# A change to a kernel

A Trainium2 kernel in raw Bass. Each change is traced through the code before it is run; then its result is given, and at the end why.

## The inputs

The reference program's inputs, by name, type and shape:

~~~text
x: float32 [32, 128, 512]
itok_B_0_7: int32 [32]
itok_B_0_8: int32 [32]
condB_tauraws: float32 [32]
cond_256: float32 [32, 128]
condB_bn2: float32 [32]
cond_1024: float32 [32, 512]
condB_zX: float32 [32]
condB_zY: float32 [32]
condB_zR: float32 [32]
L0_cond_weight: float32 [8, 512, 512]
L0_cond_bias: float32 [8, 512]
L1_cond_W1: float32 [10, 512, 128]
L1_cond_b1: float32 [10, 128]
L1_cond_W2: float32 [10, 128, 512]
L1_cond_b2: float32 [10, 512]
L1_cond_gamma: float32 [10, 512]
L1_cond_beta: float32 [10, 512]
L2_cond_tau_ctx: float32 []
L2_cond_Wg: float32 [512, 1024]
L2_cond_bg: float32 [512]
L2_cond_Wn1: float32 [128, 512]
L2_cond_bn1: float32 [128]
L2_cond_Wsoma: float32 [512, 512]
L2_cond_bsoma: float32 [512]
L2_cond_Wtemp: float32 [512, 512]
L2_cond_btemp: float32 [512]
L2_cond_Wout: float32 [512, 512]
L2_cond_gamma: float32 [512]
L2_cond_beta: float32 [512]
~~~

## The kernel

This version passes the check below. Parts that the changes do not touch are left out, as marked.

~~~python
import concourse.bass as bass
from concourse import mybir
from contextlib import ExitStack
def cond_resid_kernel(nc, x, subject, language, tau, wn2, bn2, blend, zx, zy, zr, l0_w, l0_b,
                      l1_w1, l1_b1, l1_w2, l1_b2, l1_gamma, l1_beta, tau_ctx, wg, bg, wn1, bn1,
                      wsoma, bsoma, wtemp, btemp, wout, l2_gamma, l2_beta, out):
    f32, f32r, bf16, i32 = mybir.dt.float32, mybir.dt.float32r, mybir.dt.bfloat16, mybir.dt.int32
    ALU, ACT, AX = mybir.AluOpType, mybir.ActivationFunctionType, mybir.AxisListType
    P = 128
    NB, T, C = x.shape
    NS = l0_w.shape[0]
    NL, _, H1 = l1_w1.shape
    D = tau.shape[0]
    HN = wn1.shape[1]
    CC = C // P
    Q = 8
    NK = T // Q
    KG = P // D
    NG = NK // KG
    QUAD = 32
    EPS = 1e-5
    W_TILES = [(0,), (1, 7), (2, 6), (3, 5), (4,)]
    NW = len(W_TILES)
    assert T == P and D == QUAD and C == 512 and H1 == P and HN == P and NL <= QUAD and NS <= QUAD
    with ExitStack() as ctx:
        def sb(name, shape, dt=f32):
            return ctx.enter_context(nc.sbuf_tensor(name, shape, dt))
        def sem(name):
            return ctx.enter_context(nc.semaphore(name))
# ... lines 30 to 39 left out
        PART_ROW = (0, 2 * QUAD, 3 * QUAD)
        TB = {}
        at = 0
# ... lines 43 to 48 left out
        def table(name):
            o, w = TB[name]
            return tables[:, o:o + w]
# ... lines 52 to 82 left out
        def buf(name):
            o, w = plan[name]
            return work[:, o:o + w]
# ... lines 86 to 101 left out
        def scratch(width, dt=f32):
            v = work[:, prep[0]:prep[0] + width]
            prep[0] += width
            assert prep[0] <= plan["small"][0]
            return v.bitcast(dt) if dt is not f32 else v
        raw = scratch(3 * CC * C).rearrange("p (s a c) -> p s a c", s=3, a=CC)
        lnat, lnat2 = scratch(D + 2), scratch(D + 2)
        zraw = scratch(3 * NB).rearrange("p (z b) -> p z b", z=3)
        idr = scratch(2 * NB, i32).rearrange("p (z b) -> p z b", z=2)
        idf = scratch(2 * NB).rearrange("p (z b) -> p z b", z=2)
        wn1_raw, wn2_raw, bl_raw = scratch(CC * HN).rearrange("p (a h) -> p a h", a=CC), scratch(D), scratch(C)
        e_decay = scratch(NK * D, i32).rearrange("p (k d) -> p k d", k=NK)
        e_spread = scratch(Q * KG, i32).rearrange("p (k q) -> p k q", q=Q)
        e_spread_f = scratch(Q * KG).rearrange("p (k q) -> p k q", q=Q)
        e_j, e_p = scratch(Q, i32), scratch(1, i32)
        e_j_f, p_f, alpha_j, alpha_ctx = scratch(Q), scratch(1), scratch(Q), scratch(1)
        bl_m = scratch(CC)
        bl_t = scratch(CC * D).rearrange("p (a d) -> p a d", a=CC)
        bl_rep = scratch(CC * KG * D).rearrange("p (a r d) -> p a r d", a=CC, r=KG)
        vtmp = scratch(2 * C).rearrange("p (s c) -> p s c", s=2)
        x2h = sb("x2h", [P, 2, C], f32r)
        ctxh = sb("ctxh", [P, 2, C], f32r)
        temph = sb("temph", [P, 2, C], f32r)
        sgh = ctxh
        gh = temph
        amath = sb("amath", [P, 2, C], f32r)
        ms = sb("ms", [P, T], f32r)
        msh = sb("msh", [P, T], f32r)
        bank = [ctx.enter_context(nc.psum_tensor(f"bank{i}", [P, C], f32)) for i in range(8)]
        B_XG, B_C, B_A1, B_MOD, B_WG, B_R0, B_A2, B_R1 = bank
        h1_ps, h1T_ps, mt_ps, mn_ps = (B_MOD[:, 0:HN], B_MOD[:, P:2 * P], B_MOD[:, 2 * P:3 * P],
                                       B_MOD[:, 3 * P:4 * P])
        ring = [B_R0, B_R1]
        state_bank = [B_R0, B_R1, B_WG, B_R0]
        ident_ready = sem("ident_ready")
        raw_loaded = [sem(f"raw_loaded_{n}") for n in ("wg_x", "wg_ctx", "wsoma", "wtemp", "wout")]
        wn1_loaded = sem("wn1_loaded")
        hi_made = sem("hi_made")
        lo_made = sem("lo_made")
        lo_made_pool = sem("lo_made_pool")
        wn1_hi = sem("wn1_hi")
        const_loaded = sem("const_loaded")
        const2_loaded = sem("const2_loaded")
        ids_loaded = sem("ids_loaded")
        rows_zeroed = sem("rows_zeroed")
        rows_loaded = sem("rows_loaded")
        iota_ready = sem("iota_ready")
        pool_done = sem("pool_done")
        dchain = sem("dve_step_done")
        achain = sem("act_step_done")
        lna_ready = sem("lna_ready")
        expo_ready = sem("expo_ready")
        raw_decay = sem("raw_decay")
        blend_turned = sem("blend_turned")
        blend_soft = sem("blend_soft")
        blend_back = sem("blend_back")
        blend_shift = sem("blend_shift")
        blend_exp = sem("blend_exp")
        blend_copied = sem("blend_copied")
        vj_full = sem("vj_full")
        vj_hi = sem("vj_hi")
        vj_lo = sem("vj_lo")
        tables_ready = sem("tables_ready")
        hot_ready = sem("hot_ready")
        zt_ready = sem("zt_ready")
        S = {n: sem(n) for n in ("x_loaded", "w0_loaded", "w1_loaded", "w2_loaded", "gamma_loaded", "beta_loaded",
                                 "out_stored")}
        names = """subj_set lang_set zb_set mix_set
            xT_turned xT_ready l0_done x1_ready x1T_turned x1T_ready h_done h_ready hT_turned hT_ready
            l1_done y_ready st1_ready mv1_ready ve1_ready rs1_ready nm1_ready n1_ready
            ng1_ready xb_ready x2_ready x2T_turned ctx_ready x2hi_ready x2lo_ready ctxhi_ready ctxlo_ready
            h1_done h1_ready h1T_turned h1T_ready mod_done mt_ready m_ready msh_ready ms_ready mn_turned
            amat_ready wg_done tg_ready g_ready gT_turned gT_ready w_done p_ready acc_ready soma_done
            soma_ready state_done u_ready spread_done tn_ready tn_turned temp_ready x2b_ready gate_done gate_ready sg_ready
            temphi_ready templo_ready sgTlo_ready ghi_ready glo_ready amathi_ready amatlo_ready
            sgT_turned sgT_ready out_done st2_ready mv2_ready ve2_ready rs2_ready nm2_ready n2_ready
            ng2_ready x3_ready sq_ready nb_ready nbe_ready lap_done lap_ready fin_ready""".split()
        S.update({n: sem(n) for n in names})
        def transfers(b, par):
            return 8 * b + 16 - 8 * par
        def live(b):
            return not isinstance(b, int) or 0 <= b < NB
        def past(b, n):
            return not isinstance(b, int) or b >= n
        def first(i):
            return isinstance(i, int) and i == -2
        def steps(engine, step):
            for i in (-2, -1, 0, 1):
                step(i, i % 2)
            with engine.Fori(2, NB - 3, 2) as i:
                step(i, 0)
                step(i + 1, 1)
            for i in (NB - 2, NB - 1):
                step(i, i % 2)
        MATRICES = [(wg[0:C], wg_r[:, :, 0:CC], 1.0), (wg[C:2 * C], wg_r[:, :, CC:2 * CC], 1.0),
                    (wsoma, wsoma_r, 1.0), (wtemp, wtemp_r, 1.0), (wout, wout_r, 0.5)]
        BY_POOL = 3
        N_CONST = 8
        N_CONST2 = 5
        N_POOL = 6 + 4 + 3
        ACC_AT = {j: n for n, j in enumerate(j for js in W_TILES for j in js if j)}
        block = ctx.enter_context(nc.Block())
        @block.sync
        def _(sp):
            with nc.allow_non_contiguous_dma(reason="small constant rows and columns"):
                def load_matrix(n):
                    if n >= 3:
                        sp.wait_ge(hi_made, CC * (n - 2))
                        sp.wait_ge(lo_made, CC * (n - 2))
                    sp.dma_start(raw[:, n % 3], MATRICES[n][0].rearrange("(a p) c -> p a c", p=P)).then_inc(raw_loaded[n], 16)
                sp.dma_start(ids_sb[0:1, 0, :], subject.rearrange("(a b) -> a b", a=1)).then_inc(ids_loaded, 16)
                sp.dma_start(ids_sb[0:1, 1, :], language.rearrange("(a b) -> a b", a=1)).then_inc(ids_loaded, 16)
                load_matrix(0)
                load_matrix(1)
                for dst, src in ((idr[:, 0], subject), (idr[:, 1], language), (zraw[:, 0], zx), (zraw[:, 1], zy), (zraw[:, 2], zr)):
                    sp.dma_start(dst, src.partition_broadcast(P)).then_inc(const2_loaded, 16)
                sp.dma_start(wn1_raw, wn1.rearrange("(a p) h -> p a h", p=P)).then_inc(wn1_loaded, 16)
                load_matrix(2)
                load_matrix(3)
                load_matrix(4)
                sp.wait_ge(ids_loaded, 2 * 16)
                def load_row(b):
                    s_id = sp.value_load(ids_sb[0:1, 0, bass.ds(b, 1)], min_val=0, max_val=NS - 1)
                    l_id = sp.value_load(ids_sb[0:1, 1, bass.ds(b, 1)], min_val=0, max_val=NL - 1)
                    if past(b, 1):
                        sp.wait_ge(S["l0_done"], b)
                    sp.dma_start(w0_t[:, :, :], l0_w[bass.ds(s_id, 1)].rearrange("s (a p) c -> p (s a) c", p=P)).then_inc(S["w0_loaded"], 16)
                    if past(b, 1):
                        sp.wait_ge(S["x1_ready"], b)
                    sp.dma_start(x_sb, x[bass.ds(b, 1)].rearrange("a t c -> (a t) c")).then_inc(S["x_loaded"], 16)
                    if past(b, 1):
                        sp.wait_ge(S["h_done"], b)
                    sp.dma_start(w1_t[:, :, :], l1_w1[bass.ds(l_id, 1)].rearrange("l (a p) h -> p (l a) h", p=P)).then_inc(S["w1_loaded"], 16)
                    if past(b, 1):
                        sp.wait_ge(S["l1_done"], b)
                    sp.dma_start(w2_t[:, :], l1_w2[bass.ds(l_id, 1)].rearrange("l h c -> (l h) c")).then_inc(S["w2_loaded"], 16)
                    if past(b, 1):
                        sp.wait_ge(S["ng1_ready"], b)
                    sp.dma_start(gamma_t[:, :], l1_gamma[bass.ds(l_id, 1)].rearrange("l c -> (l c)").partition_broadcast(P)).then_inc(S["gamma_loaded"], 16)
                    if past(b, 1):
                        sp.wait_ge(S["x2_ready"], b)
                    elif isinstance(b, int) and b == 0:
                        sp.wait_ge(tables_ready, 1)
                    sp.dma_start(xb, l1_beta[bass.ds(l_id, 1)].rearrange("l c -> (l c)").partition_broadcast(P)).then_inc(S["beta_loaded"], 16)
                def store_row(b):
                    sp.wait_ge(S["fin_ready"], b + 1)
                    sp.dma_start(out[bass.ds(b, 1)].rearrange("a t c -> (a t) c"), fin).then_inc(S["out_stored"], 16)
                def step(i, par):
                    if live(i + 2):
                        load_row(i + 2)
                    if live(i - 1):
                        store_row(i - 1)
                steps(sp, step)
                store_row(NB - 1)
                sp.wait_ge(S["out_stored"], 16 * NB)
        @block.gpsimd
        def _(pool):
            g_ = nc.gpsimd
            g_.memset(ident[:, :], 0.0).then_inc(pool_done, 1)
            pool.wait_ge(pool_done, 1)
            g_.affine_select(out=ident[:, :], in_=ident[:, :], compare_op=ALU.not_equal, fill=1.0, base=0,
                             pattern=[[-1, P]], channel_multiplier=1).then_inc(ident_ready, 1)
            with nc.allow_non_contiguous_dma(reason="small constant rows and columns"):
                def one(dst, src):
                    pool.dma_start(dst, src).then_inc(const_loaded, 16)
                one(bl_raw[0:D, :], blend)
                one(lnat[:, 0:D], tau.partition_broadcast(P))
                one(lnat[:, D + 1:D + 2], tau_ctx.partition_broadcast(P))
                one(wn2_raw, wn2)
                for dst, src in ((lnat[:, D:D + 1], tau), (bn2_c[:, :], bn2)):
                    one(dst, src.partition_broadcast(KG).rearrange("k (d a) -> k d a", a=1))
                one(gamma2[:, :], l2_gamma.partition_broadcast(P))
                one(beta2[:, :], l2_beta.partition_broadcast(P))
            g_.iota(e_decay, pattern=[[Q, NK], [0, D]], base=-1, channel_multiplier=-1).then_inc(iota_ready, 1)
            g_.iota(e_spread, pattern=[[0, KG], [1, Q]], base=1, channel_multiplier=0).then_inc(iota_ready, 1)
            g_.iota(e_j, pattern=[[1, Q]], base=0, channel_multiplier=0).then_inc(iota_ready, 1)
            g_.iota(e_p, pattern=[[0, 1]], base=0, channel_multiplier=1).then_inc(iota_ready, 1)
            g_.memset(ones[:, :], 1.0).then_inc(pool_done, 1)
            for n, value in enumerate((-0.5, EPS, -1.0)):
                g_.memset(scal[:, n:n + 1], value).then_inc(pool_done, 1)
            g_.memset(neigh[:, :], 0.0).then_inc(pool_done, 1)
            n_done = 6
            for cols, base, fill in ((slice(0, P), 1, 1.0), (slice(0, P), -1, 1.0), (slice(0, 1), -1, 2.0),
                                     (slice(P - 1, P), 2 - P, 2.0)):
                width = cols.stop - cols.start
                pool.wait_ge(pool_done, n_done)
                g_.affine_select(out=neigh[:, cols], in_=neigh[:, cols], compare_op=ALU.not_equal, fill=fill,
                                 base=base, pattern=[[-1, width]], channel_multiplier=1).then_inc(pool_done, 1)
                n_done += 1
            def late_constants():
                pool.wait_ge(raw_decay, 2)
                g_.affine_select(out=decay[:, :, :], in_=decay[:, :, :], compare_op=ALU.is_ge, fill=0.0, base=-1,
                                 pattern=[[Q, NK], [0, D]], channel_multiplier=-1).then_inc(pool_done, 1)
                g_.affine_select(out=spread[:, :, :], in_=spread[:, :, :], compare_op=ALU.is_ge, fill=0.0, base=0,
                                 pattern=[[-D, KG], [0, Q]], channel_multiplier=1).then_inc(pool_done, 1)
                pool.wait_ge(pool_done, N_POOL - 1)
                g_.affine_select(out=spread[:, :, :], in_=spread[:, :, :], compare_op=ALU.is_ge, fill=0.0, base=D - 1,
                                 pattern=[[D, KG], [0, Q]], channel_multiplier=-1).then_inc(pool_done, 1)
                pool.wait_ge(pool_done, N_POOL)
                pool.wait_ge(S["lang_set"], 1)
                for j in range(Q):
                    pool.wait_ge(vj_hi, j + 1)
                    g_.tensor_tensor(vj[P // 2:P, j], vtmp[P // 2:P, j % 2], vj[P // 2:P, j].bitcast(f32), ALU.subtract).then_inc(vj_lo, 1)
                pool.wait_ge(vj_lo, Q)
                for a in range(CC):
                    parts = MATRICES[BY_POOL][1]
                    pool.wait_ge(hi_made, CC * BY_POOL + a + 1)
                    g_.tensor_tensor(parts[:, 1, a], raw[:, BY_POOL % 3, a], parts[:, 0, a].bitcast(f32), ALU.subtract).then_inc(lo_made_pool, 1)
            pool.wait_ge(pool_done, n_done)
            assert n_done == N_POOL - 3
            pool.wait_ge(tables_ready, 1)
            def add_terms(B, w):
                pool.wait_ge(S["p_ready"], NW * B + w + 1)
                at_ = 0
                for j in W_TILES[w]:
                    n = NK * (Q - j)
                    dst = pj[:, 0].rearrange("p (a t) -> p a t", a=CC)[:, :, NK * j:T]
                    src = pj[:, 1 + w % 2, at_:at_ + CC * n].rearrange("p (a t) -> p a t", a=CC)
                    if ACC_AT[j] or past(B, 1):
                        pool.wait_ge(S["acc_ready"], (Q - 1) * B + ACC_AT[j])
                    g_.tensor_tensor(dst, dst, src, ALU.add).then_inc(S["acc_ready"], 1)
                    at_ += CC * n
            def rstd(par_mv, par_rs, n, b):
                pool.wait_ge(S[f"mv{n}_ready"], b + 1)
                if past(b, 1):
                    pool.wait_ge(S[f"n{n}_ready"], b)
                g_.tensor_tensor(par_rs[:, 0:1], par_mv[:, 1:2], scal[:, 1:2], ALU.add)
                g_.tensor_tensor(par_rs[:, 2:3], par_mv[:, 0:1], scal[:, 2:3], ALU.mult).then_inc(S[f"ve{n}_ready"], 1)
                pool.wait_ge(S[f"ve{n}_ready"], b + 1)
                g_.tensor_tensor(par_rs[:, 1:2], par_rs[:, 0:1], scal[:, 0:1], ALU.pow).then_inc(S[f"rs{n}_ready"], 1)
                pool.wait_ge(S[f"rs{n}_ready"], b + 1)
                g_.tensor_tensor(par_rs[:, 2:3], par_rs[:, 2:3], par_rs[:, 1:2], ALU.mult).then_inc(S[f"nm{n}_ready"], 1)
            def step(i, par):
                A, B, Cr = i + 2, i + 1, i
                if live(A):
                    if past(A, 1):
                        pool.wait_ge(S["l0_done"], A)
                    g_.tensor_copy(subj_rows[:, :], subj_hot[:, bass.ds(A, 1)].to_broadcast([P, T])).then_inc(S["subj_set"], 1)
                    if past(A, 1):
                        pool.wait_ge(S["l1_done"], A)
                    g_.tensor_copy(lang_rows[:, :], lang_hot[:, bass.ds(A, 1)].to_broadcast([P, T])).then_inc(S["lang_set"], 1)
                if first(i):
                    late_constants()
                if live(B):
                    pool.wait_ge(S["x2_ready"], B + 1)
                    if past(B, 2):
                        pool.wait_ge(S["x3_ready"], B - 1)
                    g_.tensor_tensor(x2b[:, 1 - par], x2, beta2[:, :], ALU.add).then_inc(S["x2b_ready"], 1)
                    pool.wait_ge(S["ctxhi_ready"], B + 1)
                    g_.tensor_tensor(ctxh[:, 1], ctxT, ctxh[:, 0].bitcast(f32), ALU.subtract).then_inc(S["ctxlo_ready"], 1)
                if live(Cr):
                    if past(Cr, 2):
                        pool.wait_ge(S["fin_ready"], Cr - 1)
                    g_.tensor_copy(zb[:, par], zt[:, bass.ds(Cr, 1), :].rearrange("p a z -> p (a z)")).then_inc(S["zb_set"], 1)
                    pool.wait_ge(S["zb_set"], Cr + 1)
                    if past(Cr, 1):
                        pool.wait_ge(S["lap_done"], Cr)
                    g_.tensor_tensor(mixt, neigh[:, :], zb[:, par, 1:2].to_broadcast([P, P]), ALU.mult).then_inc(S["mix_set"], 1)
                    g_.tensor_tensor(mixi, ident[:, :], zb[:, par, 0:1].to_broadcast([P, P]), ALU.mult).then_inc(S["mix_set"], 1)
                    pool.wait_ge(S["mix_set"], 3 * Cr + 2)
                    g_.tensor_tensor(mix, mixt, mixi, ALU.add).then_inc(S["mix_set"], 1)
                if live(B):
                    pool.wait_ge(S["ghi_ready"], B + 1)
                    g_.tensor_tensor(gh[:, 1], g, gh[:, 0].bitcast(f32), ALU.subtract).then_inc(S["glo_ready"], 1)
                    for w in range(1, NW - 1):
                        add_terms(B, w)
                if live(A):
                    pool.wait_ge(S["beta_loaded"], 16 * (A + 1))
                    pool.wait_ge(S["x1_ready"], A + 1)
                    g_.tensor_tensor(xb, xb, x1, ALU.add).then_inc(S["xb_ready"], 1)
                if live(Cr):
                    rstd(mv_c, rs_c, 2, Cr)
                if live(A):
                    rstd(mv_a, rs_a, 1, A)
                if live(Cr):
                    pool.wait_ge(S["n2_ready"], Cr + 1)
                    g_.tensor_tensor(x3, x3, gamma2[:, :], ALU.mult).then_inc(S["ng2_ready"], 1)
                    pool.wait_ge(S["ng2_ready"], Cr + 1)
                    g_.tensor_tensor(x3, x3, x2b[:, par], ALU.add).then_inc(S["x3_ready"], 1)
                    pool.wait_ge(S["x3_ready"], Cr + 1)
                    if past(Cr, 1):
                        pool.wait_ge(S["lap_ready"], Cr)
                    g_.tensor_tensor(nb[:, 1:C - 1], x3[:, 0:C - 2], x3[:, 2:C], ALU.add).then_inc(S["nb_ready"], 1)
                    g_.tensor_tensor(nb[:, 0:C:C - 1], x3[:, 1:C - 1:C - 3], x3[:, 1:C - 1:C - 3], ALU.add).then_inc(S["nbe_ready"], 1)
                if live(B):
                    add_terms(B, NW - 1)
            steps(pool, step)
        @block.scalar
        def _(act):
            a_ = nc.scalar
            with nc.allow_non_contiguous_dma(reason="small constant rows"):
                act.wait_ge(rows_zeroed, 1)
                for name, src in (("b0", l0_b), ("b1", l1_b1), ("b2", l1_b2), ("bg", bg), ("bsoma", bsoma),
                                  ("btemp", btemp), ("bn1", bn1)):
                    o, w = TB[name]
                    if len(src.shape) == 1:
                        src = src.rearrange("(a c) -> a c", a=1)
                    act.dma_start(work[0:src.shape[0], o:o + w], src).then_inc(rows_loaded, 16)
            def hi_parts(n):
                act.wait_ge(raw_loaded[n], 16)
                _, parts, factor = MATRICES[n]
                for a in range(CC):
                    a_.activation(parts[:, 0, a], raw[:, n % 3, a], ACT.Copy, scale=factor).then_inc(hi_made, 1)
            hi_parts(0)
            hi_parts(1)
            act.wait_ge(wn1_loaded, 16)
            a_.activation(wn1_r[:, 0], wn1_raw, ACT.Copy).then_inc(wn1_hi, 1)
            hi_parts(2)
            act.wait_ge(const_loaded, N_CONST * 16)
            a_.activation(wn2_t[:, :].rearrange("p (r d) -> p r d", r=KG), wn2_raw.unsqueeze(1).to_broadcast([P, KG, D]), ACT.Copy).then_inc(wn1_hi, 1)
            a_.activation(lnat2, lnat, ACT.Abs).then_inc(achain, 1)
            act.wait_ge(achain, 1)
            a_.activation(lnat2, lnat2, ACT.Exp, scale=-1.0).then_inc(achain, 1)
            act.wait_ge(achain, 2)
            a_.activation(lnat2, lnat2, ACT.Ln, bias=1.0).then_inc(achain, 1)
            hi_parts(3)
            act.wait_ge(blend_shift, 1)
            a_.activation(bl_t, bl_t, ACT.Exp).then_inc(blend_exp, 1)
            act.wait_ge(expo_ready, 1)
            a_.activation(decay[:, :, :], decay[:, :, :], ACT.Exp).then_inc(raw_decay, 1)
            a_.activation(spread[:, :, :], e_spread_f, ACT.Exp, scale=lnat[:, D:D + 1]).then_inc(raw_decay, 1)
            a_.activation(alpha_j, e_j_f, ACT.Exp, scale=lnat[:, D:D + 1]).then_inc(achain, 1)
            a_.activation(alpha_ctx, lnat[:, D + 1:D + 2], ACT.Exp).then_inc(achain, 1)
            act.wait_ge(tables_ready, 1)
            def late_constants(half):
                if half == 0:
                    hi_parts(4)
                for j in range(Q // 2 * half, Q // 2 * (half + 1)):
                    act.wait_ge(vj_full, j + 1)
                    a_.activation(vj[:, j], vtmp[:, j % 2], ACT.Copy).then_inc(vj_hi, 1)
            def step(i, par):
                A, B, Cr = i + 2, i + 1, i
                if live(B):
                    act.wait_ge(S["ctx_ready"], B + 1)
                    if past(B, 1):
                        act.wait_ge(S["wg_done"], B)
                    a_.activation(ctxh[:, 0], ctxT, ACT.Copy).then_inc(S["ctxhi_ready"], 1)
                if live(B):
                    act.wait_ge(S["h1_done"], B + 1)
                    if past(B, 1):
                        act.wait_ge(S["h1T_turned"], B)
                    a_.activation(h1, h1_ps, ACT.Gelu).then_inc(S["h1_ready"], 1)
                if live(Cr):
                    act.wait_ge(S["temp_ready"], Cr + 1)
                    act.wait_ge(S["state_done"], NG * (Cr + 1))
                    a_.activation(temph[:, 0], tempT, ACT.Copy).then_inc(S["temphi_ready"], 1)
                    act.wait_ge(S["gate_done"], Cr + 1)
                    act.wait_ge(S["templo_ready"], Cr + 1)
                    a_.activation(sg, B_C[:, :], ACT.Tanh, scale=0.5).then_inc(S["gate_ready"], 1)
                if live(B):
                    act.wait_ge(S["h1T_turned"], B + 1)
                    if past(B, 1):
                        act.wait_ge(S["mod_done"], B)
                    a_.activation(h1T, h1T_ps, ACT.Copy).then_inc(S["h1T_ready"], 1)
                if live(A):
                    act.wait_ge(S["xT_turned"], A + 1)
                    if past(A, 1):
                        act.wait_ge(S["h_done"], A)
                    if past(A, 2):
                        act.wait_ge(S["tn_turned"], A - 1)
                    a_.activation(actT, B_A1[:, :], ACT.Copy).then_inc(S["xT_ready"], 1)
                if live(B):
                    act.wait_ge(S["mod_done"], B + 1)
                    if past(B, 1):
                        act.wait_ge(S["m_ready"], B)
                    a_.activation(mt, mt_ps, ACT.Tanh, bias=bn2_c[:, :], scale=0.5).then_inc(S["mt_ready"], 1)
                    act.wait_ge(S["wg_done"], B + 1)
                    if past(B, 1):
                        act.wait_ge(S["glo_ready"], B)
                        act.wait_ge(S["gT_turned"], B)
                    a_.activation(g, B_WG[:, :], ACT.Tanh, scale=0.5).then_inc(S["tg_ready"], 1)
                if live(Cr):
                    act.wait_ge(S["sgT_turned"], Cr + 1)
                    if past(Cr, 1):
                        act.wait_ge(S["out_done"], Cr)
                    a_.activation(sgh[:, 0], B_C[:, :], ACT.Copy).then_inc(S["sgT_ready"], 1)
                if live(B):
                    act.wait_ge(S["gT_turned"], B + 1)
                    if past(B, 1):
                        act.wait_ge(S["p_ready"], NW * B)
                    a_.activation(gT.rearrange("p (a q k) -> p a q k", a=CC, q=Q),
                                  B_XG[:, :].rearrange("p (a k q) -> p a q k", a=CC, q=Q), ACT.Copy).then_inc(S["gT_ready"], 1)
                    act.wait_ge(S["amat_ready"], B + 1)
                    if past(B, 1):
                        act.wait_ge(S["state_done"], NG * B)
                        act.wait_ge(S["gate_done"], B)
                    a_.activation(amath[:, 0], amat, ACT.Copy).then_inc(S["amathi_ready"], 1)
                    act.wait_ge(S["g_ready"], B + 1)
                    a_.activation(gh[:, 0], g, ACT.Copy).then_inc(S["ghi_ready"], 1)
                if first(i):
                    late_constants(0)
                if live(A):
                    act.wait_ge(S["x1T_turned"], A + 1)
                    act.wait_ge(S["l0_done"], A + 1)
                    a_.activation(actT, B_A1[:, :], ACT.Copy).then_inc(S["x1T_ready"], 1)
                    act.wait_ge(S["h_done"], A + 1)
                    if past(A, 1):
                        act.wait_ge(S["hT_turned"], A)
                    a_.activation(h, B_A1[:, 0:H1], ACT.Relu).then_inc(S["h_ready"], 1)
                if live(A):
                    act.wait_ge(S["hT_turned"], A + 1)
                    if past(A, 1):
                        act.wait_ge(S["l1_done"], A)
                    a_.activation(hT, B_A1[:, H1:2 * H1], ACT.Copy).then_inc(S["hT_ready"], 1)
                if first(i):
                    late_constants(1)
                if live(Cr):
                    act.wait_ge(S["nm2_ready"], Cr + 1)
                    act.wait_ge(S["out_done"], Cr + 1)
                    if past(Cr, 1):
                        act.wait_ge(S["sq_ready"], Cr)
                        act.wait_ge(S["nbe_ready"], Cr)
                        act.wait_ge(S["nb_ready"], Cr)
                        act.wait_ge(S["lap_done"], Cr)
                    a_.activation(x3, B_C[:, :], ACT.Identity, scale=rs_c[:, 1:2], bias=rs_c[:, 2:3]).then_inc(S["n2_ready"], 1)
                if live(A):
                    act.wait_ge(S["nm1_ready"], A + 1)
                    if past(A, 1):
                        act.wait_ge(S["x2_ready"], A)
                    a_.activation(n1, y, ACT.Identity, scale=rs_a[:, 1:2], bias=rs_a[:, 2:3]).then_inc(S["n1_ready"], 1)
                if live(B):
                    act.wait_ge(S["soma_done"], B + 1)
                    if past(B, 1):
                        act.wait_ge(S["sg_ready"], B)
                    a_.activation(soma, B_MOD[:, :], ACT.Gelu).then_inc(S["soma_ready"], 1)
                if live(A):
                    act.wait_ge(S["x2T_turned"], A + 1)
                    if past(A, 1):
                        act.wait_ge(S["soma_done"], A)
                    a_.activation(x2h[:, 0], B_XG[:, :], ACT.Copy).then_inc(S["x2hi_ready"], 1)
                if live(B):
                    act.wait_ge(S["spread_done"], NG * (B + 1))
                    if live(A):
                        act.wait_ge(S["h_done"], A + 1)
                    if past(B, 1):
                        act.wait_ge(S["tn_turned"], B)
                    a_.activation(tn, B_WG[:, :], ACT.Copy).then_inc(S["tn_ready"], 1)
                if live(Cr):
                    act.wait_ge(S["x3_ready"], Cr + 1)
                    if past(Cr, 1):
                        act.wait_ge(S["fin_ready"], Cr)
                    a_.activation(sq, x3, ACT.Square).then_inc(S["sq_ready"], 1)
            steps(act, step)
        @block.vector
        def _(dve):
# ... lines 547 to 549 left out
            def link(ins):
                ins.then_inc(dchain, 1)
                done[0] += 1
                dve.wait_ge(dchain, done[0])
            def lo_parts(n):
                _, parts, factor = MATRICES[n]
                for a in range(CC):
                    dve.wait_ge(hi_made, CC * n + a + 1)
                    v_.scalar_tensor_tensor(parts[:, 1, a], raw[:, n % 3, a], factor, parts[:, 0, a].bitcast(f32),
                                            ALU.mult, ALU.subtract).then_inc(lo_made, 1)
            for r in range(KG):
                link(v_.memset(lo_rows[r * D:(r + 1) * D, :], float(r % 2)))
# ... lines 562 to 565 left out
            for part in range(3):
                rows = slice(PART_ROW[part], PART_ROW[part] + QUAD)
                if part:
                    before = slice(PART_ROW[part - 1], PART_ROW[part - 1] + QUAD)
                    link(v_.tensor_tensor(work[rows, 0:n_table], work[before, 0:n_table], tables[before, :], ALU.subtract))
                link(v_.tensor_copy(tables[rows, :], work[rows, 0:n_table]))
            dve.wait_ge(wn1_hi, 1)
            link(v_.tensor_tensor(wn1_r[:, 1], wn1_raw, wn1_r[:, 0].bitcast(f32), ALU.subtract))
            dve.wait_ge(const2_loaded, N_CONST2 * 16)
            dve.wait_ge(const_loaded, N_CONST * 16)
# ... lines 576 to 590 left out
            link(v_.tensor_reduce(out=bl_m, in_=bl_ps, op=ALU.max, axis=AX.X))
            v_.tensor_tensor(bl_t, bl_ps, bl_m.unsqueeze(2).to_broadcast([P, CC, D]), ALU.subtract).then_inc(blend_shift, 1)
            dve.wait_ge(blend_exp, 1)
            link(v_.tensor_reduce(out=bl_m, in_=bl_t, op=ALU.add, axis=AX.X))
# ... lines 595 to 614 left out
            def late_constants(half):
                for j in ((0, 1, 2, 3), (4, 5, 6, 7))[half]:
                    if j >= 2:
                        dve.wait_ge(vj_lo, j - 1)
                    v_.tensor_scalar(vtmp[:, j % 2], blend_n[:, :], alpha_j[:, j:j + 1], None, ALU.mult).then_inc(vj_full, 1)
                    if j == 3:
                        lo_parts(2)
                if half:
                    lo_parts(4)
            def stats(src, st, n, b):
                v_.bn_stats(st, src).then_inc(S[f"st{n}_ready"], 1)
                dve.wait_ge(S[f"st{n}_ready"], b + 1)
                if past(b, 1):
                    dve.wait_ge(S[f"nm{n}_ready"], b)
            def aggregate(st, mv, n):
                v_.bn_aggr(mv, st).then_inc(S[f"mv{n}_ready"], 1)
            def states_blend(B, s_):
                dve.wait_ge(S["state_done"], NG * B + s_ + 1)
                if past(B, 1) and s_ == 0:
                    dve.wait_ge(S["spread_done"], NG * B)
                v_.tensor_tensor(u[:, s_], state_bank[s_][:, :], blend_n[:, :], ALU.mult).then_inc(S["u_ready"], 1)
# ... lines 636 to 653 left out
            def step(i, par):
                A, B, Cr = i + 2, i + 1, i
                if live(Cr):
# ... lines 657 to 663 left out
                    dve.wait_ge(S["temphi_ready"], Cr + 1)
                    v_.tensor_tensor(temph[:, 1], tempT, temph[:, 0].bitcast(f32), ALU.subtract).then_inc(S["templo_ready"], 1)
                    dve.wait_ge(S["gate_ready"], Cr + 1)
                    dve.wait_ge(S["soma_ready"], Cr + 1)
                    v_.scalar_tensor_tensor(sg, sg, 1.0, soma, ALU.add, ALU.mult).then_inc(S["sg_ready"], 1)
                if live(B):
# ... lines 670 to 674 left out
                    v_.tensor_tensor(ms[:, :].rearrange("p (q k) -> p q k", q=Q), m.rearrange("p (k q) -> p q k", q=Q),
                                     msh[:, :].bitcast(f32).rearrange("p (k q) -> p q k", q=Q), ALU.subtract).then_inc(S["ms_ready"], 1)
                    dve.wait_ge(S["tg_ready"], B + 1)
                    v_.scalar_tensor_tensor(g, g, 1.0, x2, ALU.add, ALU.mult).then_inc(S["g_ready"], 1)
                if live(Cr):
                    dve.wait_ge(S["sgT_ready"], Cr + 1)
                    v_.tensor_tensor(sgh[:, 1], B_C[:, :], sgh[:, 0].bitcast(f32), ALU.subtract).then_inc(S["sgTlo_ready"], 1)
                if live(B):
                    dve.wait_ge(S["mn_turned"], B + 1)
# ... lines 684 to 687 left out
                if live(B):
                    dve.wait_ge(S["gT_ready"], B + 1)
                    chunk_terms(B, 0)
                    dve.wait_ge(S["amathi_ready"], B + 1)
                    v_.tensor_tensor(amath[:, 1], amat, amath[:, 0].bitcast(f32), ALU.subtract).then_inc(S["amatlo_ready"], 1)
                    chunk_terms(B, 1)
                if first(i):
# ... lines 695 to 700 left out
                    v_.tensor_tensor(x1, B_A2[:, :], x_sb, ALU.add).then_inc(S["x1_ready"], 1)
# ... lines 702 to 726 left out
                if first(i):
                    dve.wait_ge(pool_done, N_POOL)
                    dve.wait_ge(vj_lo, Q)
                    dve.wait_ge(lo_made, CC * 4)
                    dve.wait_ge(lo_made_pool, CC)
                    dve.wait_ge(wn1_hi, 2)
                if live(A):
# ... lines 734 to 745 left out
                if live(A):
                    dve.wait_ge(S["x2hi_ready"], A + 1)
                    v_.tensor_tensor(x2h[:, 1], B_XG[:, :], x2h[:, 0].bitcast(f32), ALU.subtract).then_inc(S["x2lo_ready"], 1)
                    if past(A, 1):
                        dve.wait_ge(S["ctxlo_ready"], A)
# ... lines 751 to 767 left out
            def turn(dst, src, n=CC):
                for a in range(n):
                    ins = nc.tensor.transpose(dst[:, a * P:(a + 1) * P], src[:, a * P:(a + 1) * P], ident[:, :])
                return ins
            def whole(dst, lhs, rhs, blocks=range(CC), start=False):
                for a in blocks:
                    ins = mm(dst, lhs[:, a * P:(a + 1) * P], rhs[:, a], start=(start and a == 0), stop=(a == CC - 1))
                return ins
            def split_hi(dst, lhs, rhs, first=0, blocks=range(CC), start=False):
                for a in blocks:
                    for part in range(2):
                        ins = mm(dst, lhs[0][:, a * P:(a + 1) * P], rhs[:, part, first + a],
                                 start=(start and a + part == 0), stop=False)
                return ins
            def split_lo(dst, lhs, rhs, first=0, blocks=range(CC), stop=False):
                for a in blocks:
                    ins = mm(dst, lhs[1][:, a * P:(a + 1) * P], rhs[:, 0, first + a], start=False, stop=(stop and a == CC - 1))
                return ins
            def split(dst, lhs, rhs, first=0, blocks=range(CC), stop=False):
                split_hi(dst, lhs, rhs, first, blocks)
                return split_lo(dst, lhs, rhs, first, blocks, stop)
# ... lines 789 to 817 left out
            def state(B, s_):
                if s_ < 2:
                    pe.wait_ge(S["p_ready"], NW * B + NW - 1 + s_)
                elif s_ == 2:
                    pe.wait_ge(S["tg_ready"], B + 1)
                else:
                    pe.wait_ge(S["u_ready"], NG * B + 1)
                for a_part, g_part in ((0, 0), (0, 1), (1, 0)):
                    ins = mm(state_bank[s_][:, :], amath[:, a_part, s_ * P:(s_ + 1) * P], gh[:, g_part],
                             start=(a_part + g_part == 0), stop=(a_part == 1))
                ins.then_inc(S["state_done"], 1)
            def soma_part(B, blocks):
                if blocks[0] == 0:
                    mm(B_MOD[:, :], ones[:, :], table("bsoma"), start=True, stop=False)
                ins = split(B_MOD[:, :], x2_parts, wsoma_r, blocks=blocks, stop=True)
                if blocks[-1] == CC - 1:
                    ins.then_inc(S["soma_done"], 1)
            def spread_states(B):
                pe.wait_ge(S["u_ready"], NG * (B + 1))
                for s_ in range(NG):
                    ins = mm(B_WG[s_ * QUAD:(s_ + 1) * QUAD, :], spread[:, :, :].rearrange("p k q -> p (k q)"), u[:, s_],
                             start=True, stop=True, tile_position=(0, s_ * QUAD))
                    ins.then_inc(S["spread_done"], 1)
# ... lines 841 to 955 left out
_INS = ["x", "itok_B_0_7", "itok_B_0_8", "condB_tauraws", "cond_256", "condB_bn2", "cond_1024", "condB_zX",
# ... lines 957 to 960 left out
_IN_OUT = {"L0_cond_weight", "L2_cond_Wg", "L2_cond_Wn1", "cond_256", "L2_cond_Wsoma", "L2_cond_Wtemp", "L2_cond_Wout"}
def kernel(**inputs):
# ... lines 963 to 967 left out
    for name in _INS:
# ... lines 969 to 974 left out
        args.append(nc.dram_tensor(f"in_{name}", a.shape, mybir.dt.from_np(a.dtype), kind="ExternalInput").ap())
    shape = arrays["in_x"].shape
    args.append(nc.dram_tensor("out_0", shape, mybir.dt.float32, kind="ExternalOutput").ap())
# ... lines 978 to 981 left out
~~~

## The check

Each version is built for the chip and then run in the instruction-level simulator with its race detector on. The run must end, and the outputs must be finite and agree with the reference within bounds. A version can fail by a data race, a semaphore race, a deadlock, NaN or inf, wrong values, a read of memory that it has not written, or a refusal by the build. The simulator fills memory that was never written with NaN and refuses most reads of bytes that still belong to an earlier tile. The race detector takes semaphore waits and drains, with what follows from them, as order. Queue order serves between TensorE's matmuls and transposes, except in the row-tile case below; on another engine it does not order a compute instruction's write after an earlier compute instruction's read, whatever the distance. It also counts as data races, when nothing orders them, two engines on one PSUM bank and 32-partition quadrant, reads included; two matmuls from different row tiles of one tiling mode into one bank and quadrant; and two Pool instructions in which different Q7 cores both read or both write the same 16 partitions, the cores being counted from each operand's start partition. A wait on an engine's compute instruction covers its earlier compute instructions. Most reads of SBUF or PSUM bytes last written under another tensor's name are refused, padding included.

## Change 1, to the kernel above

~~~diff
--- before.py
+++ after.py
@@ -302,12 +302,11 @@
                 for j in range(Q):
                     pool.wait_ge(vj_hi, j + 1)
                     g_.tensor_tensor(vj[P // 2:P, j], vtmp[P // 2:P, j % 2], vj[P // 2:P, j].bitcast(f32), ALU.subtract).then_inc(vj_lo, 1)
-                pool.wait_ge(vj_lo, Q)
-                for a in range(CC):
-                    parts = MATRICES[BY_POOL][1]
-                    pool.wait_ge(hi_made, CC * BY_POOL + a + 1)
-                    g_.tensor_tensor(parts[:, 1, a], raw[:, BY_POOL % 3, a], parts[:, 0, a].bitcast(f32), ALU.subtract).then_inc(lo_made_pool, 1)
             pool.wait_ge(pool_done, n_done)
+            for a in range(CC):
+                parts = MATRICES[BY_POOL][1]
+                pool.wait_ge(hi_made, CC * BY_POOL + a + 1)
+                g_.tensor_tensor(parts[:, 1, a], raw[:, BY_POOL % 3, a], parts[:, 0, a].bitcast(f32), ALU.subtract).then_inc(lo_made_pool, 1)
             assert n_done == N_POOL - 3
             pool.wait_ge(tables_ready, 1)
             def add_terms(B, w):
@@ -342,6 +341,7 @@
                     g_.tensor_copy(lang_rows[:, :], lang_hot[:, bass.ds(A, 1)].to_broadcast([P, T])).then_inc(S["lang_set"], 1)
                 if first(i):
                     late_constants()
+                    pool.wait_ge(vj_lo, Q)
                 if live(B):
                     pool.wait_ge(S["x2_ready"], B + 1)
                     if past(B, 2):
~~~

### Trace

1. The diff, hunk by hunk.
 - Hunk 1 takes the `BY_POOL` loop (matrix 3, `wtemp_r`, `raw[:, 0]`, `hi_made`, `lo_made_pool`) and its leading `pool.wait_ge(vj_lo, Q)` out of `late_constants`. The loop now stands after `pool.wait_ge(pool_done, n_done)` and before `pool.wait_ge(tables_ready, 1)`.
 - Hunk 2 puts `pool.wait_ge(vj_lo, Q)` right after the call of `late_constants()` in `step`.

2. Operands of the moved loop. For a = 0..3 it waits for `hi_made` >= 13, 14, 15, 16. It reads `raw[:, 0, a]` and `parts[:, 0, a]` and writes `parts[:, 1, a]`. Activation increments `hi_made` in queue order: matrix 0 gives 1..4, matrix 1 gives 5..8, matrix 2 gives 9..12, matrix 3 gives 13..16. Value 13+a therefore means that high part a of matrix 3 is complete. That instruction follows `act.wait_ge(raw_loaded[n], 16)` with n = 3, the full DMA count, so raw slot 0 holds `wtemp`. Factor 1.0 makes the plain subtract the right one. All operands are in SBUF, and the instruction itself is unchanged.

3. Can slot 0 still hold matrix 0, or be overwritten early? `load_matrix(3)` waits for `hi_made` and `lo_made` >= 4, then loads `raw[:, 0]`. Matrix 4 goes to slot 1. No later matrix uses slot 0. Row work may reuse the scratch, but the gate `dve.wait_ge(lo_made_pool, CC)` remains, and the reads now end sooner. An earlier last read cannot conflict with a later reuse.

4. Does the earlier blocking wait close a cycle? Pool now stops for `hi_made` 16 before it reaches `tables_ready`. Activation reaches `hi_parts(3)` after `wn1_loaded`, `const_loaded` at 128 and `raw_loaded[3]`. Pool issued its eight constant DMAs before the loop, and the iotas, memsets and `neigh` selects also stand before it. `raw_loaded[3]` needs `lo_made` 4 from Vector. Could Vector need later Pool work for that? Every Pool instruction after the loop stands behind `tables_ready`. Activation runs `hi_parts(3)` before the Exp that raises `blend_exp`, and Vector's printed `dve.wait_ge(blend_exp, 1)` precedes the omitted lines up to 614. The placement of `lo_parts(0)` and the increment of `tables_ready` are in omitted lines. In the old version Activation also passed `hi_parts(3)` before its own `tables_ready` wait, without Pool having passed its own. Nothing it needed lay beyond the new stopping point, provided that the tables follow the blend softmax, as the printed order indicates.

5. After the loop, `late_constants` for i = -2 still waits for `raw_decay` 2, then runs the three selects to `pool_done` 13 and the vj loop. Trip j = 0 waits for `vj_hi` 1, and trip 7 for 8. Vector waits for `vj_lo` j-1 before reusing `vtmp`; at j = 2 this is 1. Activation calls `late_constants(0)` and `(1)` as before. Moving the matrix loop takes no `vj_lo` increment away.

6. The vj instructions start at partition 64, so core 0 is counted on partitions 64..79, where a full-width instruction uses core 4. Does an added full-width subtract conflict with them? The four now precede the vj loop. Between them stand `pool.wait_ge(pool_done, N_POOL)` and `pool.wait_ge(S["lang_set"], 1)`. The `lang_set` increment comes from a copy issued after the loop, so that wait covers all four subtracts.

7. The other side of the vj loop: the removed block carried the `vj_lo` wait that kept later full-width work behind vj. At i = -2, B = -1 and Cr = -2 are not live, so the next Pool instruction is the `xb` add for A = 0. The new `pool.wait_ge(vj_lo, Q)` stands before it and needs all 8 increments. The Trainium skill's GPSIMD reference asks for exactly such a completion wait between different cores' work, and it is present.

8. Neighbours of the moved loop: before it are memsets, iotas and the `neigh` selects; `pool_done` 10 precedes it and covers these earlier Pool instructions. After it come the `subj_rows` and `lang_rows` copies, also from partition 0, with the same core mapping. The four subtracts write disjoint a slices.

9. Who relied on `lo_made_pool` 4 to cover earlier Pool work? The Vector gate also names `pool_done` 13 and `vj_lo` 8, so selects and vj are covered separately. Only the `subj_set` and `lang_set` copies lose that cover. They have their own semaphores, whose consumers are in omitted lines. `lang_set` and `subj_set` precede the vj work, so `vj_lo` 8 covers them at that gate too.

10. Could writing `wtemp_r` low parts early hit another live use? Its declaration is omitted. Activation already writes the high half of the same buffer at this stage, and `scratch` carves its views from `work`. No printed line shows an alias.

11. Weighing: the riskiest access is the full-width subtract near the half-width vj instructions. It closes with `pool.wait_ge(S["lang_set"], 1)` before and the relocated `vj_lo` wait after. The remaining risk is an omitted dependency of the startup chain. The forecast is a pass.

Verdict before the run: it passes the check (chance of passing: 93 in 100).

### Result

The version passed the check.

## Why change 1 passed

A near version failed with a data race:

~~~text
RaceCondition: Serialization hazard (Pool instruction with Q7 core 0 reading SBUF partitions 64-79 then Pool instruction with Q7 core 4 reading SBUF partitions 64-79): the earlier instruction is Pool instruction #45 and engine Pool is only synchronized with Pool instructions through #43 when the current instruction issues; two Q7 cores both reading, or both writing, the same 16 SBUF partitions at the same time can corrupt data and hang the Pool engine (seen on trn2 hardware). Make the Pool engine wait for the earlier instruction's completion before it issues the current one.
Earlier instruction:
[cut]
~~~

From that version to this one:

~~~diff
--- before.py
+++ after.py
@@ -342,4 +342,5 @@
                 if first(i):
                     late_constants()
+                    pool.wait_ge(vj_lo, Q)
                 if live(B):
                     pool.wait_ge(S["x2_ready"], B + 1)
~~~

The riskiest place is the end of the eight `vj` subtracts, which start at partition 64, so core 0 serves partitions 64-79. The next Pool instruction at i = -2 is the full-width add into `xb`, where core 4 serves them. The block moved away had stood there with `pool.wait_ge(vj_lo, Q)`. The added `pool.wait_ge(vj_lo, Q)` after `late_constants()` restores the completion wait for all eight subtracts.

The near version differs only by that line. Its message names core 0, then core 4, reading 64-79, with #45 outstanding and synchronization through #43. That fits j = 7 as #45 and j = 5 as #43: `vj_hi` at 8 follows `vj_full` at 8, before which Vector waited for `vj_lo` 6. The later instruction is cut from the message; likely it is the `xb` add. `x1_ready` and `beta_loaded` evidently do not cover #45.

On the other side, the moved subtracts precede the `lang_rows` copy, so `pool.wait_ge(S["lang_set"], 1)` covers them before `vj` begins. The deciding rule comes from the message; the skill's GPSIMD page asks for a completion wait between different cores' dependent accesses.

On a chip. No chip run of this version is shown, and a pass in the simulator leaves that open.

The trace in hindsight. Step 7 decided it: it named the lost `vj_lo` wait, the next instruction and the line that restores the order. Step 6 closed the opposite side through `lang_set`. Step 7 overstated its source: the GPSIMD page asks for the wait where an instruction reads partitions that a different core wrote in the preceding one, while the `xb` add reads nothing that `vj` wrote, so the rule that applies is the check's rule on two cores at the same 16 partitions. Recounted: `hi_made` 13 to 16, `pool_done` 10 then 13, eight constant DMAs, `vj_lo` 8.

Step 4 rested on left-out lines for `tables_ready` and `lo_parts(0)`; the pass settles its doubt about a startup cycle. Step 10 rested on the unprinted declaration of `wtemp_r`, and step 9 left the consumers of `subj_set` and `lang_set` unseen; the pass shows no fault there in the simulator.

To carry over. When a block of Pool work is moved away from Pool instructions that start at another partition, check whether its leading completion wait also separated them from whatever Pool instruction now comes next, and recheck the cores counted from each start partition.
